# A change to a kernel

A Trainium2 kernel in raw Bass. Each change is traced through the code before it is run; then its result is given, and at the end why.

## The inputs

From the reference program:

~~~python
kernel_name = 'mk_gnn_preln_d2_gnn_r32_8db48f'
~~~

The reference program's inputs, by name, type and shape:

~~~text
x: float32 [625, 512]
src: int32 [10000]
dst: int32 [10000]
edge_type_3: int32 [10000]
node_type_3: int32 [625]
L0_gnn_W_rel: float32 [3, 512, 512]
L0_gnn_b_rel: float32 [3, 512]
L0_gnn_W_self: float32 [3, 512, 512]
L0_gnn_b_self: float32 [3, 512]
L1_gnn_W_qkv: float32 [1536, 512]
L1_gnn_b_qkv: float32 [1536]
L1_gnn_W_ff: float32 [512, 512]
L1_gnn_b_ff: float32 [512]
~~~

## The kernel

This version passes the check below. Parts that the changes do not touch are left out, as marked.

~~~python
from contextlib import ExitStack
import concourse.bass as bass
from concourse import mybir
F32 = mybir.dt.float32
F32R = mybir.dt.float32r
F16 = mybir.dt.float16
F8 = mybir.dt.float8e4
I32 = mybir.dt.int32
ALU = mybir.AluOpType
ACT = mybir.ActivationFunctionType
AX = mybir.AxisListType
P = 128
# ... lines 13 to 15 left out
def gnn_kernel(nc, x_d, src_d, dst_d, etype_d, ntype_d, wrel_d, brel_d, wself_d, bself_d,
               wqkv_d, bqkv_d, wff_d, bff_d, out_d):
    N, D = x_d.shape
    E = src_d.shape[0]
    R = wrel_d.shape[0]
    T = wself_d.shape[0]
    DK = 64
    H = D // DK
    KD = D // P
    NT = -(-N // P)
    NP = NT * P
    LAST = N - (NT - 1) * P
    EC = -(-E // P)
    ETAIL = E - (EC - 1) * P
    WIN = 32
    NW = NP // WIN
    G = 6
# ... lines 33 to 38 stand in the diff
            return ctx.enter_context(nc.sbuf_tensor(name, shape, dt))
        def sem(name):
            return ctx.enter_context(nc.semaphore(name))
        xs = sb("xs", [P, NT, D], F32)
        ident = sb("ident", [P, P], F32)
        ident16 = sb("ident16", [P, P], F16)
        b0 = sb("b0", [R + T, D], F32)
# ... lines 46 to 49 left out
        edge_keys = sb("edge_keys", [P, 2, 96], F32)
        ntype_i = sb("ntype_i", [NT, P], I32)
        ntype_f = sb("ntype_f", [NT, P], F32)
        type_mask = sb("type_mask", [P, NT, T], F32)
        mask6 = sb("mask6", [P, NT, R + T], F16)
        sel6 = sb("sel6", [P, R, R + T], F16)
        cnt6 = sb("cnt6", [R + T, NP], F32)
        bqkv_r = sb("bqkv_r", [3 * KD, P], F32)
        bqk = sb("bqk", [P, 2 * KD], F32)
# ... lines 59 to 62 left out
        win_c = sb("win_c", [NW, 4], F32)
        bounds = sb("bounds", [1, 3, 32], I32)
        bounds_f = sb("bounds_f", [1, 4, 32], F32)
# ... lines 66 to 71 stand in the diff
        denom = sb("denom", [P, NT, H], F32)
        recip = sb("recip", [P, 2, H], F32)
        norm = sb("norm", [P, 2, H], F32)
        Z_BYTES = 2 * KD * NP * 4
        W_BYTES = 2 * KD * D * 4
        RAW_BYTES = KD * D * 4
# ... lines 78 to 80 left out
        def place(name, offset, shape, dt):
            t = nc.alloc_sbuf_tensor_at(name, shape, dt, offset=arena0 + offset)
            return t
        o_z1, o_z0 = 0, Z_BYTES
        o_w = 2 * Z_BYTES
        o_raw = o_w + 2 * W_BYTES
        o_r4 = o_raw + 2 * RAW_BYTES + 2048
        o_ss = o_r4 + 4 * 4 * D * 2 * 4
        hT = place("hT", o_z1, [P, 2, KD, NP], F32R)
        zT = [place("zT_even", o_z0, [P, 2, KD, NP], F32R), place("zT_odd", o_z1, [P, 2, KD, NP], F32R)]
        h2T = place("h2T", o_z1, [P, 2, KD, NP], F32R)
        w_hl = [place(f"w_hl{i}", o_w + i * W_BYTES, [P, 2, KD, D], F32R) for i in range(2)]
        raw = [place(f"raw{i}", o_raw + i * RAW_BYTES, [P, KD, D], F32) for i in range(2)]
# ... lines 94 to 105 stand in the diff
        q_st = place("q_st", o_z0, [P, H, NP], F32R)
        k_hi = place("k_hi", o_z0 + 20480, [P, H, NP], F32R)
# ... lines 108 to 119 stand in the diff
        s_nodes = sem("s_nodes")
        s_x = sem("s_x")
        s_bias = sem("s_bias")
        s_raw = [sem("s_raw0"), sem("s_raw1")]
# ... lines 124 to 136 stand in the diff
        s_wlo = sem("s_wlo")
        s_unit = sem("s_unit")
        s_uhi = sem("s_uhi")
        s_ufree = sem("s_ufree")
        s_gemm = sem("s_gemm")
        s_acc = sem("s_acc")
        s_mc = sem("s_mc")
        s_ln = sem("s_ln")
        s_h16lo = sem("s_h16lo")
        s_mask = sem("s_mask")
        s_qk = sem("s_qk")
# ... lines 148 to 151 left out
        s_exp = sem("s_exp")
        s_tr = sem("s_tr")
# ... lines 154 to 162 left out
        s_ff = sem("s_ff")
        s_xb = sem("s_xb")
# ... lines 165 to 218 stand in the diff
            sp.wait_ge(s_fill, 3)
            for k, arr in enumerate((dst_d, etype_d, src_d)):
                k = (1, 2, 0)[k]
                sp.dma_start(edges_i[0:EC - 1, k, :],
                             arr[0:(EC - 1) * P].rearrange("(c p) -> c p", p=P)).then_inc(s_edges, 16)
                sp.dma_start(edges_i[EC - 1:EC, k, 0:ETAIL],
# ... lines 225 to 231 stand in the diff
                    w = wself_d[q].rearrange("(k p) n -> p k n", p=P)
                elif q < NWT:
# ... lines 234 to 246 left out
        def _(pool):
# ... lines 248 to 263 left out
            nc.gpsimd.iota(iota[:], [[1, R * NP]], base=0, channel_multiplier=0,
                           allow_small_or_imprecise_dtypes=True).then_inc(s_fill, 1)
            pool.wait_ge(s_fill, 7)
            nc.gpsimd.tensor_copy(ident16[:], ident[:]).then_inc(s_fill, 1)
            nc.gpsimd.memset(sel6[:], 0.0).then_inc(s_fill, 1)
            nc.gpsimd.memset(mask6[:], 0.0).then_inc(s_fill, 1)
            nc.gpsimd.memset(eps_c[:], EPS).then_inc(s_fill, 1)
# ... lines 271 to 280 stand in the diff
                pool.wait_ge(s_ln, n + 1)
# ... lines 282 to 294 stand in the diff
                        pool.wait_ge(s_kcl, 2 * a + hh)
                    nc.gpsimd.tensor_copy(k_lo[other:other + 64, 2 * a + hh, :],
                                          k_lo[me:me + 64, 2 * a + hh, :].bitcast(F32)).then_inc(s_kcl, 1)
# ... lines 298 to 304 left out
        def _(act):
# ... lines 306 to 313 left out
            act.dma_start(b0[0:R, :], brel_d).then_inc(s_bias, 16)
            act.dma_start(b0[R:R + T, :], bself_d).then_inc(s_bias, 16)
            act.dma_start(bqkv_r[:], bqkv_d.rearrange("(o p) -> o p", p=P)).then_inc(s_bias, 16)
            act.dma_start(bv_rows[:], bqkv_d[2 * D:3 * D].partition_broadcast(P)).then_inc(s_bias, 16)
# ... lines 318 to 327 stand in the diff
                nc.scalar.activation(rstd[:, layer, t0:t1, 0], mv[:, layer, t0:t1, 1], ACT.Sqrt,
                                     bias=eps_c[:]).then_inc(s_std, 1)
            def store_window(w):
                act.wait_ge(s_win, w + 1)
                nc.scalar.activation(adjT[:, :, :, w * WIN:(w + 1) * WIN],
                                     banks[:, w % 2, 0:NT * R * WIN].rearrange("p (t r i) -> p t r i", t=NT, r=R),
                                     ACT.Copy).then_inc(s_adj, 1)
# ... lines 335 to 343 stand in the diff
                    return
                act.wait_ge(s_unit, number[u] + 1)
# ... lines 346 to 352 stand in the diff
                                               bank(u).rearrange("p (k i) -> p k i", k=KD), ACT.Relu)
                elif kind == "z":
                    _, r, dt, half = u
                    ins = nc.scalar.activation(zT[r % 2][:, 0, dt, half * HALF:(half + 1) * HALF],
                                               bank(u)[:, 0:HALF], ACT.Copy)
                elif kind == "wt":
                    _, g, kt = u
                    if u == ("wt", 0, 0):
                        act.wait_ge(s_mask, len(m_units))
                    to = wqkvT[:, 0, kt, g * D:(g + 1) * D] if g < 3 else wffT[:, 0, kt, :]
# ... lines 363 to 390 stand in the diff
                    if n_ln >= 2:
                        act.wait_ge(s_mask, n_ln - 1)
# ... lines 393 to 401 left out
                unit_part(u)
                if u[0] == "k" and u[2] == 1:
# ... lines 404 to 410 stand in the diff
            for step in attention:
                kind, n = step
# ... lines 413 to 421 stand in the diff
                    act.wait_ge(s_tr, n + 1)
                    if 4 * n + 3 >= NT * H:
                        act.wait_ge(s_pv, (4 * n + 3 - NT * H) // (2 * NT) + 1)
# ... lines 425 to 439 left out
        def _(dve):
            links = [0]
            def chain(ins):
                links[0] += 1
                ins.then_inc(s_chain, 1)
                dve.wait_ge(s_chain, links[0])
            dve.wait_ge(s_edges, 96)
            dve.wait_ge(s_fill, 11)
            nc.vector.tensor_reduce(chunk_mm[:, 0:1], edges_i[:, 1, :], AX.X, ALU.min).then_inc(s_keys, 1)
            nc.vector.tensor_reduce(chunk_mm[:, 1:2], edges_i[:, 1, :], AX.X, ALU.max).then_inc(s_keys, 1)
            nc.vector.tensor_copy(edges_f[:, 0, :], edges_i[:, 0, :]).then_inc(s_keys, 1)
            nc.vector.scalar_tensor_tensor(out=edges_f[:, 1, :], in0=edges_i[:, 2, :], scalar=float(NP),
# ... lines 452 to 457 stand in the diff
            chain(nc.vector.tensor_scalar(cover[:, 0, :], low, win_iota[:, 1:2], None, ALU.is_lt))
            chain(nc.vector.scalar_tensor_tensor(out=cover[:, 1, :], in0=high, scalar=win_iota[:, 0:1],
                                                 in1=cover[:, 0, :], op0=ALU.is_ge, op1=ALU.mult))
            chain(nc.vector.tensor_tensor_reduce(cover[:, 2, :], cover[:, 1, :], c_iota[:, 0, :], 1.0, 0.0,
                                                 ALU.mult, ALU.max, win_c[:, 1:2]))
# ... lines 463 to 469 stand in the diff
            chain(nc.vector.scalar_tensor_tensor(out=bounds_f[:, 2, 0:NW], in0=bounds_f[:, 0, 0:NW], scalar=1.0,
                                                 in1=bounds_f[:, 1, 0:NW], op0=ALU.add, op1=ALU.max))
            chain(nc.vector.tensor_tensor(bounds_f[:, 3, 0:NW], bounds_f[:, 2, 0:NW], bounds_f[:, 0, 0:NW],
                                          ALU.subtract))
            chain(nc.vector.tensor_reduce(bounds_f[:, 3, 31:32], bounds_f[:, 3, 0:NW], AX.X, ALU.max))
            nc.vector.tensor_copy(bounds[:, 0, 0:NW], bounds_f[:, 0, 0:NW]).then_inc(s_keys, 1)
# ... lines 476 to 523 stand in the diff
                    nc.vector.tensor_tensor(
                        adjT_res[:, :, :, w * WIN:(w + 1) * WIN],
# ... lines 526 to 528 left out
            def unit_part(u):
# ... lines 530 to 534 left out
                if kind in ("hT", "h2T"):
                    it = u[1]
                    to = hT if kind == "hT" else h2T
# ... lines 538 to 540 left out
                    ).then_inc(s_ufree, 1)
                elif kind == "self":
# ... lines 543 to 548 stand in the diff
                        nc.vector.scalar_tensor_tensor(out=self_sum[:, it, :], in0=b, scalar=m,
                                                       in1=self_sum[:, it, :], op0=ALU.mult, op1=ALU.add
                                                       ).then_inc(s_ufree, 1)
                elif kind == "cnt":
                    half = u[1]
                    nc.vector.tensor_copy(cnt6[:, half * HALF:(half + 1) * HALF], b[0:R + T, 0:HALF]
                                          ).then_inc(s_ufree, 1)
                elif kind == "z":
                    _, r, dt, half = u
# ... lines 558 to 576 left out
                elif kind == "v":
                    jt = u[1]
                    dve.wait_ge(s_bias, 80)
                    nc.vector.tensor_tensor(v_sb[:, jt, :], b, bv_rows[:], ALU.add).then_inc(s_ufree, 1)
                elif kind == "q":
                    nc.vector.engine_nop().then_inc(s_ufree, 1)
                    if u[2] == 1:
                        split_q(u[1])
                else:
# ... lines 586 to 628 stand in the diff
                    chain(nc.vector.tensor_tensor(self_sum[:, it, :], banks[:, it, :], self_sum[:, it, :],
                                                  ALU.add))
                    chain(nc.vector.scalar_tensor_tensor(out=xs[:, it, :], in0=self_sum[:, it, :], scalar=0.0,
                                                         in1=xs[:, it, :], op0=ALU.max, op1=ALU.add))
                    statistics(1, it).then_inc(s_var, 1)
                    dve.wait_ge(s_std, 2 + it)
# ... lines 635 to 640 left out
            for step in attention:
                kind, n = step
                if kind == "smax":
# ... lines 644 to 654 stand in the diff
                    dve.wait_ge(s_tr, n + 1)
                    if 4 * n + 3 >= NT * H:
                        dve.wait_ge(s_pv, (4 * n + 3 - NT * H) // (2 * NT) + 1)
# ... lines 658 to 683 left out
        def _(pe):
            mm = nc.tensor.matmul
            PASSES = ((0, 0), (0, 1), (1, 0))
            pe.wait_ge(s_fill, 7)
            pe.wait_ge(s_keys, 2)
            for k in range(2):
# ... lines 690 to 724 stand in the diff
                turn(w, True)
                with pe.If(hi[w] > lo[w] + G):
                    with pe.Fori(lo[w] + G, hi[w], G):
                        turn(w, False)
                mm(banks[:, w % 2, 500:501], ident16[:], ident16[:, 0:1], start=False, stop=True,
                   skip_group_check=True).then_inc(s_win, 1)
            def take_bank(u):
                if number[u] >= 3:
                    pe.wait_ge(s_ufree, number[u] - 2)
            def unit(u):
                kind = u[0]
                take_bank(u)
                b = bank(u)
# ... lines 738 to 755 stand in the diff
                    cols = slice(half * HALF, (half + 1) * HALF)
# ... lines 757 to 763 stand in the diff
                        if a < z:
                            mm(b[0:R + T, a - half * HALF:z - half * HALF], mask6[:, it, :],
                               ident16[:, a - it * P:z - it * P], start=(a == half * HALF), stop=False,
                               skip_group_check=True)
# ... lines 768 to 793 left out
                elif kind == "m":
# ... lines 795 to 797 left out
                    def add(adj, pick, start, stop):
                        for n, (r, jt) in enumerate(pick):
                            rows = (jt - tiles[0]) * P
                            ins = mm(b[:, rows:rows + P], adj[:, jt, r, it * P:(it + 1) * P], ident16[:],
                                     start=(start and n == 0), stop=(stop and n == len(pick) - 1),
                                     skip_group_check=True)
# ... lines 804 to 808 left out
                elif kind == "wt":
                    _, g, kt = u
                    q = NWT + g
                    pe.wait_ge(s_raw[q % 2], 16 * (q // 2 + 1))
                    for o in range(4):
                        ins = nc.tensor.transpose(b[:, o * P:(o + 1) * P], raw[q % 2][:, o, kt * P:(kt + 1) * P],
                                                  ident[:])
# ... lines 816 to 822 stand in the diff
                        for pw, ph in PASSES:
                            ins = mm(b[:, 0:HALF], wqkvT[:, pw, kt, o:o + P],
# ... lines 825 to 831 left out
            def gemm(to, lhs, it, weights, c0, cn, start=True):
                n = 0
                for kt in range(KD):
                    for pl, pw in PASSES:
                        ins = mm(to, lhs[:, pl, kt, it * P:(it + 1) * P], weights[:, pw, kt, c0:c0 + cn],
                                 start=(start and n == 0), stop=(n == 3 * KD - 1), skip_group_check=True)
                        n += 1
# ... lines 839 to 863 stand in the diff
                if kind == "score":
                    it, h = divmod(n, H)
                    if n == 0:
                        pe.wait_ge(s_qk, 8 * KD)
# ... lines 868 to 877 left out
                elif kind == "turn":
                    pe.wait_ge(s_exp, n + 1)
                    if n == 0:
                        pe.wait_ge(s_ufree, len(ring))
                    for jt in range(NT):
                        s = n * NT + jt
                        f = s // 4
# ... lines 885 to 891 stand in the diff
                    it, a = divmod(n, KD)
                    f = ((2 * n + 2) * NT - 1) // 4
# ... lines 894 to 926 left out
    _, values = nc.values_load_multi_w_load_instructions(
        bounds[0:1, row, 0:nw], engines=(eng.engine,), min_val=0, max_val=last,
        skip_runtime_bounds_check_because="the vector engine clamped them")
# ... lines 930 to 932 left out
def kernel(**inputs):
# ... lines 934 to 938 left out
    for name in INPUTS:
        a = np.ascontiguousarray(inputs[name])
        arrays[f"in_{name}_dram"] = a
        args.append(nc.dram_tensor(f"in_{name}_dram", a.shape, mybir.dt.from_np(a.dtype), kind="ExternalInput").ap())
    shape = inputs["x"].shape
    args.append(nc.dram_tensor("out_0_dram", shape, F32, kind="ExternalOutput").ap())
# ... lines 945 to 947 left out
~~~

## The check

Each version is built for the chip and then run in the instruction-level simulator with its race detector on. The run must end, and the outputs must be finite and agree with the reference within bounds. A version can fail by a data race, a semaphore race, a deadlock, NaN or inf, wrong values, a read of memory that it has not written, or a refusal by the build. The simulator fills memory that was never written with NaN and refuses most reads of bytes that still belong to an earlier tile. The race detector takes semaphore waits and drains, with what follows from them, as order. Queue order serves between TensorE's matmuls and transposes, except in the row-tile case below; on another engine it does not order a compute instruction's write after an earlier compute instruction's read, whatever the distance. It also counts as data races, when nothing orders them, two engines on one PSUM bank and 32-partition quadrant, reads included; two matmuls from different row tiles of one tiling mode into one bank and quadrant; and two Pool instructions in which different Q7 cores both read or both write the same 16 partitions, the cores being counted from each operand's start partition. A wait on an engine's compute instruction covers its earlier compute instructions. Most reads of SBUF or PSUM bytes last written under another tensor's name are refused, padding included.

## Change 1, to the kernel above

~~~diff
--- before.py
+++ after.py
@@ -33,6 +33,7 @@
     HALF = NP // 2
     NWT = R + T
     SCALE = float(DK) ** -0.5
+    NS, NPR = 3, 6
     assert (N, D, E, R, T) == (625, 512, 10000, 3, 3)
     with ExitStack() as ctx:
         def sb(name, shape, dt):
@@ -66,6 +67,7 @@
         stats = sb("stats", [P, NT, 6], F32)
         mv = sb("mv", [P, 2, NT, 2], F32)
         rstd = sb("rstd", [P, 2, NT, 2], F32)
+        shift0 = sb("shift0", [P, NT], F32)
         eps_c = sb("eps_c", [P, 1], F32)
         mask_add = sb("mask_add", [P, NT, NP], F32)
         neg_max = sb("neg_max", [P, NT, H], F32)
@@ -94,12 +96,12 @@
         h16 = place("h16", o_r4, [P, 2, NT, D], F16)
         adjT = place("adjT", o_r4 + 10240, [P, NT, R, NP], F16)
         adjT_res = place("adjT_res", o_r4 + 29440, [P, NT, R, NP], F8)
-        src_hot = place("src_hot", o_r4 + 39040, [P, G, NP], F16)
-        dst_hot = place("dst_hot", o_r4 + 46720, [P, G, R, WIN], F16)
-        iota = place("iota", o_r4 + 47872, [P, R, NP], F16)
-        mcount = place("mcount", o_r4 + 51712, [P, 2, 512], F32)
-        edges_f = place("edges_f", o_r4 + 51712, [EC, 2, P], F32)
-        mlog = place("mlog", o_r4 + 55808, [P, 2, 512], F32)
+        src_hot = place("src_hot", o_r4 + 39040, [P, 2, G, NP], F16)
+        dst_hot = place("dst_hot", o_r4 + 54400, [P, 2, G, R * WIN], F16)
+        iota = place("iota", o_r4 + 56704, [P, R, NP], F16)
+        mcount = place("mcount", o_r4 + 39040, [P, 2, 512], F32)
+        edges_f = place("edges_f", o_r4 + 60544, [EC, 2, P], F32)
+        mlog = place("mlog", o_r4 + 43136, [P, 2, 512], F32)
         self_sum = place("self_sum", o_ss, [P, NT, D], F32)
         wqkvT = place("wqkvT", o_r4, [P, 2, KD, 3 * D], F32R)
         wffT = place("wffT", o_r4 + 49152, [P, 2, KD, D], F32R)
@@ -108,12 +110,12 @@
         k_lo = place("k_lo", o_z0 + 40960, [P, H, NP], F32R)
         v_sb = place("v_sb", o_z0 + 61440, [P, NT, D], F32)
         qk_f = place("qk_f", o_ss, [P, 2, NP], F32)
-        s_sb = place("s_sb", o_r4, [P, 2, NP], F32)
-        p_sb = place("p_sb", o_r4 + 5120, [P, 4, NP], F32)
-        pT = place("pT", o_r4 + 15360, [P, NT * H, P], F32)
-        msg_f = place("msg_f", o_r4 + 35840, [P, KD, P], F32)
-        r_sb = place("r_sb", o_r4 + 37888, [P, KD, P], F32)
-        msgT = place("msgT", o_r4 + 39936, [P, 2, 2, KD, P], F32R)
+        s_sb = place("s_sb", o_r4, [P, NS, NP], F32)
+        p_sb = place("p_sb", o_r4 + 7680, [P, NPR, NP], F32)
+        pT = place("pT", o_z1, [P, NT * H, P], F32)
+        msg_f = place("msg_f", o_r4 + 23040, [P, KD, P], F32)
+        r_sb = place("r_sb", o_r4 + 25088, [P, KD, P], F32)
+        msgT = place("msgT", o_r4 + 27136, [P, 2, 2, KD, P], F32R)
         banks = ctx.enter_context(nc.psum_tensor("banks", [P, 8, 512], F32))
         s_fill = sem("s_fill")
         s_edges = sem("s_edges")
@@ -124,13 +126,16 @@
         s_keys = sem("s_keys")
         s_prep = sem("s_prep")
         s_chain = sem("s_chain")
-        s_hot = sem("s_hot")
-        s_slot = sem("s_slot")
+        s_src = [sem("s_src0"), sem("s_src1")]
+        s_dst = [sem("s_dst0"), sem("s_dst1")]
+        s_slot = [sem("s_slot0"), sem("s_slot1")]
         s_win = sem("s_win")
         s_adj = sem("s_adj")
         s_res = sem("s_res")
         s_var = sem("s_var")
+        s_norm0 = sem("s_norm0")
         s_std = sem("s_std")
+        s_y0 = sem("s_y0")
         s_y = sem("s_y")
         s_h16hi = sem("s_h16hi")
         s_whi = sem("s_whi")
@@ -165,54 +170,62 @@
         s_x1 = sem("s_x1")
         s_fin = sem("s_fin")
         s_out = [sem("s_out0"), sem("s_out1")]
-        units = []
-        side = []
-        for it in range(NT):
-            units.append(("hT", it, 0))
-        for t in range(T):
-            for it in range(NT):
-                units.append(("self", t, it))
-        assert len(units) == NW
-        n_side = len(units)
-        units += [("cnt", half, 0) for half in range(2)]
+        side = {w: [] for w in range(NW)}
+        side[1] = [("hT", 0, 0), ("hT", 1, 0)]
+        side[2] = [("hT", 2, 0), ("hT", 3, 0)]
+        side[3] = [("hT", 4, 0), ("self", 0, 0)]
+        for n in range(1, T * NT):
+            side[3 + n].append(("self", n // NT, n % NT))
         def z_units(r):
             return [("z", r, dt, half) for dt in range(KD) for half in range(2)]
-        units += z_units(0) + z_units(1) + [("gemm", 0)] + z_units(2) + [("gemm", 1)]
-        units += [("m", it, part) for it in range(NT) for part in range(2)]
-        units += [("wt", g, kt) for g in range(3) for kt in range(KD)]
-        units += [("gemm", 2), ("ln", 0), ("ln", 1), ("wt", 3, 0), ("wt", 3, 1), ("h2T", 0, 0), ("ln", 2),
-                  ("wt", 3, 2), ("wt", 3, 3), ("h2T", 1, 0), ("ln", 3), ("v", 0, 0), ("h2T", 2, 0), ("ln", 4),
-                  ("v", 1, 0), ("h2T", 3, 0), ("v", 2, 0), ("h2T", 4, 0), ("v", 3, 0), ("v", 4, 0)]
-        units += [("q", a, half) for a in range(KD) for half in range(2)]
-        units += [("k", a, half) for a in range(KD) for half in range(2)]
-        schedule = units
-        ring = [u for u in units if u[0] not in ("gemm", "ln")]
+        schedule = [("cnt", half, 0) for half in range(2)] + z_units(0) + z_units(1)
+        for it in range(NT):
+            schedule += [("gemm", 0, it), ("m", it, 0), ("m", it, 1)]
+        schedule += z_units(2)
+        wt_units = [("wt", g, kt) for g in range(3) for kt in range(KD)]
+        for it in range(NT):
+            schedule += [("gemm", 1, it)] + wt_units[3 * it:3 * it + 3]
+        for it in range(NT):
+            schedule.append(("gemm", 2, it))
+            if it >= 2:
+                schedule.append(("h2T", it - 2, 0))
+            schedule.append(("ln", it))
+            if it < KD:
+                schedule.append(("wt", 3, it))
+        schedule += [("v", 0, 0), ("v", 1, 0), ("h2T", 3, 0), ("v", 2, 0), ("h2T", 4, 0), ("v", 3, 0), ("v", 4, 0)]
+        schedule += [("k", a, half) for a in range(KD) for half in range(2)]
+        schedule += [("q", a, half) for a in range(KD) for half in range(2)]
+        ring = [u for w in range(NW) for u in side[w]] + [u for u in schedule if u[0] not in ("gemm", "ln")]
         number = {u: n for n, u in enumerate(ring)}
         def bank(u):
             return banks[:, 5 + number[u] % 3, :]
+        def used_weights(eng, q):
+            if q < T:
+                eng.wait_ge(s_unit, number[("self", q, NT - 1)] + 1)
+            else:
+                eng.wait_ge(s_gemm, q - T + 1)
         act_units = [u for u in ring if u[0] in ("hT", "z", "wt", "h2T", "q", "k")]
         act_done = {u: n + 1 for n, u in enumerate(act_units)}
         m_units = [u for u in ring if u[0] == "m"]
         def m_cols(part):
             return (0, 4 * P) if part == 0 else (4 * P, P)
         attention = []
+        LAG = 3
         for m in range(NT * H + 8):
             if m < NT * H:
                 attention += [("score", m), ("smax", m), ("exp", m)]
-            if 0 <= m - 2 < NT * H:
-                attention.append(("turn", m - 2))
-                attention += [("fill", f) for f in range(NT * NT * H // 4)
-                              if (4 * f + 3) // NT == m - 2]
+            if 0 <= m - LAG < NT * H:
+                attention.append(("turn", m - LAG))
+                attention += [("fill", f) for f in range(NT * NT * H // 4) if (4 * f + 3) // NT == m - LAG]
             if m >= 10 and (m - 10) % H == 0 and (m - 10) // H < NT:
-                attention.append(("norm", (m - 10) // H))
-                attention.append(("rb", (m - 10) // H))
-            if m >= 5 and (m - 5) % 2 == 0 and (m - 5) // 2 < NT * KD:
-                attention.append(("pv", (m - 5) // 2))
-            if m >= 12 and (m - 12) % H == 0 and (m - 12) // H < NT:
-                attention.append(("msg", (m - 12) // H))
-            if m >= 13 and (m - 13) % H == 0 and (m - 13) // H < NT:
-                attention.append(("ff", (m - 13) // H))
-                attention.append(("out", (m - 13) // H))
+                attention += [("norm", (m - 10) // H), ("rb", (m - 10) // H)]
+            if m >= LAG + 3 and (m - LAG - 3) % 2 == 0 and (m - LAG - 3) // 2 < NT * KD:
+                attention.append(("pv", (m - LAG - 3) // 2))
+            if m >= LAG + 10 and (m - LAG - 10) % H == 0:
+                attention.append(("msg", (m - LAG - 10) // H))
+            if m >= LAG + 11 and (m - LAG - 11) % H == 0:
+                attention += [("ff", (m - LAG - 11) // H), ("out", (m - LAG - 11) // H)]
+        WINDOW_CHUNKS, BOUNDS, EDGE_KEYS, MASKS, BIASES = 6, 9, 10, 14, 16
         block = ctx.enter_context(nc.Block())
         @block.sync
         def _(sp):
@@ -225,7 +238,7 @@
                              arr[(EC - 1) * P:E].rearrange("(c p) -> c p", c=1)).then_inc(s_edges, 16)
             for q in range(NWT + 4):
                 if q >= 2 and q - 2 < NWT:
-                    sp.wait_ge(s_wlo, q - 1)
+                    sp.wait_ge(s_wlo, KD * (q - 1))
                 elif q >= 2:
                     sp.wait_ge(s_unit, number[("wt", q - 2 - NWT, KD - 1)] + 1)
                 if q < T:
@@ -271,10 +284,24 @@
             pool.wait_ge(s_fill, 14)
             for r in range(R):
                 nc.gpsimd.memset(sel6[:, r, r:r + 1], 1.0).then_inc(s_fill, 1)
-            for q in range(NWT):
+            def weights_lo(q, kt):
                 pool.wait_ge(s_whi, q + 1)
-                nc.gpsimd.tensor_tensor(w_hl[q % 2][:, 1], raw[q % 2][:], w_hl[q % 2][:, 0].bitcast(F32),
-                                        ALU.subtract).then_inc(s_wlo, 1)
+                nc.gpsimd.tensor_tensor(w_hl[q % 2][:, 1, kt], raw[q % 2][:, kt],
+                                        w_hl[q % 2][:, 0, kt].bitcast(F32), ALU.subtract).then_inc(s_wlo, 1)
+            pieces = {0: [(0, 0), (0, 1)], 1: [(0, 2), (0, 3)]}
+            for q, w0 in ((1, 2), (2, 9), (3, 14)):
+                for kt in range(KD):
+                    pieces[w0 + kt] = [(q, kt)]
+            for w in range(NW):
+                for q, kt in pieces.get(w, []):
+                    weights_lo(q, kt)
+                if w in (1, 2, 3, 4, 5):
+                    it = w - 1
+                    pool.wait_ge(s_h16hi, it + 1)
+                    nc.gpsimd.tensor_tensor(h16[:, 1, it, :], self_sum[:, it, :], h16[:, 0, it, :], ALU.subtract
+                                            ).then_inc(s_h16lo, 1)
+            for kt in range(KD):
+                weights_lo(4, kt)
             for n, u in enumerate(m_units):
                 _, it, part = u
                 c0, cn = m_cols(part)
@@ -282,13 +309,15 @@
                 pool.wait_ge(s_ufree, number[u] + 1)
                 nc.gpsimd.tensor_tensor(mask_add[:, it, c0:c0 + cn], mask_add[:, it, c0:c0 + cn],
                                         mlog[:, n % 2, 0:cn], ALU.subtract).then_inc(s_mask, 1)
+            for kt in range(KD):
+                weights_lo(5, kt)
             for it in range(NT):
                 pool.wait_ge(s_bias, 80)
-                pool.wait_ge(s_y, NT + it + 1)
+                pool.wait_ge(s_y, it + 1)
                 nc.gpsimd.tensor_tensor(xs[:, it, :], xs[:, it, :], bff_rows[:], ALU.add).then_inc(s_xb, 1)
             pool.wait_ge(s_xb, NT)
             for a in range(KD):
-                pool.wait_ge(s_qk, 4 * KD + 4 * (a + 1))
+                pool.wait_ge(s_qk, 4 * (a + 1))
                 for hh in range(2):
                     me, other = 64 * hh, 64 - 64 * hh
                     if a or hh:
@@ -318,10 +347,8 @@
             act.dma_start(bff_rows[:], bff_d.partition_broadcast(P)).then_inc(s_bias, 16)
             def weights_hi(q):
                 act.wait_ge(s_raw[q % 2], 16 * (q // 2 + 1))
-                if q - 2 >= T:
-                    act.wait_ge(s_gemm, q - 2 - T + 1)
-                elif q >= 2:
-                    act.wait_ge(s_unit, number[("self", q - 2, NT - 1)] + 1)
+                if q >= 2:
+                    used_weights(act, q - 2)
                 nc.scalar.activation(w_hl[q % 2][:, 0], raw[q % 2][:], ACT.Copy).then_inc(s_whi, 1)
             def standard_deviation(layer, t0, t1, count):
                 act.wait_ge(s_var, count)
@@ -335,9 +362,13 @@
             weights_hi(0)
             act.wait_ge(s_fill, 19)
             standard_deviation(0, 0, NT, 1)
-            for it in range(NT):
-                act.wait_ge(s_y, it + 1)
-                nc.scalar.activation(h16[:, 0, it, :], self_sum[:, it, :], ACT.Relu).then_inc(s_h16hi, 1)
+            act.wait_ge(s_norm0, 1)
+            def rows0(it):
+                how = dict(bias=shift0[:, it:it + 1], scale=rstd[:, 0, it, 1:2])
+                nc.scalar.activation(self_sum[:, it, :], xs[:, it, :], ACT.Relu, **how).then_inc(s_y0, 1)
+                nc.scalar.activation(h16[:, 0, it, :], xs[:, it, :], ACT.Relu, **how).then_inc(s_h16hi, 1)
+            for it in range(2):
+                rows0(it)
             def unit_part(u):
                 kind = u[0]
                 if kind not in ("hT", "z", "wt", "h2T", "q", "k"):
@@ -346,7 +377,7 @@
                 if kind == "hT":
                     it = u[1]
                     ins = nc.scalar.activation(hT[:, 0, :, it * P:(it + 1) * P],
-                                               bank(u).rearrange("p (k i) -> p k i", k=KD), ACT.Relu)
+                                               bank(u).rearrange("p (k i) -> p k i", k=KD), ACT.Copy)
                 elif kind == "h2T":
                     it = u[1]
                     ins = nc.scalar.activation(h2T[:, 0, :, it * P:(it + 1) * P],
@@ -363,28 +394,29 @@
                     ins = nc.scalar.activation(to, bank(u), ACT.Copy)
                 else:
                     _, a, half = u
-                    n = a if kind == "q" else KD + a
+                    n = a if kind == "k" else KD + a
                     if n == 0:
-                        act.wait_ge(s_keys, 14)
+                        act.wait_ge(s_keys, BIASES)
                     if n >= 2:
                         act.wait_ge(s_qk, 4 * (n - 1))
                     ins = nc.scalar.activation(qk_f[:, n % 2, half * HALF:(half + 1) * HALF], bank(u)[:, 0:HALF],
                                                ACT.Identity, bias=bqk[:, n:n + 1],
                                                scale=-SCALE if kind == "q" else 1.0)
                 ins.then_inc(s_uhi, 1)
-            w_at = {2: 1, 11: 2, 15: 3}
+            w_at = {3: 1, 8: 2, 13: 3, 18: 4}
             for w in range(NW):
                 store_window(w)
+                if w < 3:
+                    rows0(2 + w)
+                if w >= 1:
+                    for u in side[w - 1]:
+                        unit_part(u)
                 if w in w_at:
                     weights_hi(w_at[w])
-                if w >= 1:
-                    unit_part(ring[w - 1])
-            unit_part(ring[NW - 1])
-            pending = {("z", 1, 0, 0): 4, ("z", 2, 0, 0): 5}
             n_ln = 0
-            for u in schedule[n_side:]:
-                if u in pending:
-                    weights_hi(pending[u])
+            for u in schedule:
+                if u == ("z", 2, 0, 0):
+                    weights_hi(5)
                 if u[0] == "m":
                     cn = m_cols(u[2])[1]
                     act.wait_ge(s_mc, n_ln + 1)
@@ -404,7 +436,7 @@
                     a = u[1]
                     for hh in range(2):
                         me, other = 64 * hh, 64 - 64 * hh
-                        act.wait_ge(s_qk, 4 * KD + 4 * a + hh + 1)
+                        act.wait_ge(s_qk, 4 * a + hh + 1)
                         nc.scalar.activation(k_hi[other:other + 64, 2 * a + hh, :],
                                              k_hi[me:me + 64, 2 * a + hh, :].bitcast(F32), ACT.Copy
                                              ).then_inc(s_kcp, 1)
@@ -413,9 +445,9 @@
                 if kind == "exp":
                     it, h = divmod(n, H)
                     act.wait_ge(s_smax, n + 1)
-                    if n >= 4:
-                        act.wait_ge(s_tr, -(-(n - 3) * NT // 4))
-                    nc.scalar.activation(p_sb[:, n % 4, :], s_sb[:, n % 2, :], ACT.Exp, scale=-1.0,
+                    if n >= NPR:
+                        act.wait_ge(s_tr, -(-(n - NPR + 1) * NT // 4))
+                    nc.scalar.activation(p_sb[:, n % NPR, :], s_sb[:, n % NS, :], ACT.Exp, scale=-1.0,
                                          bias=neg_max[:, it, h:h + 1],
                                          accum_out=denom[:, it, h:h + 1]).then_inc(s_exp, 1)
                 elif kind == "fill" and n % 2 == 0:
@@ -452,6 +484,14 @@
                                            in1=edges_i[:, 1, :], op0=ALU.mult, op1=ALU.add).then_inc(s_keys, 1)
             dve.wait_ge(s_nodes, 32)
             nc.vector.tensor_copy(ntype_f[:], ntype_i[:]).then_inc(s_keys, 1)
+            def statistics(layer, it):
+                chain(nc.vector.bn_stats(stats[:, it, :], xs[:, it, :]))
+                return nc.vector.bn_aggr(mv[:, layer, it, :], stats[:, it, :])
+            def normalise(layer, it, to):
+                nc.vector.tensor_scalar(to, xs[:, it, :], mv[:, layer, it, 0:1], rstd[:, layer, it, 1:2],
+                                        ALU.subtract, ALU.mult).then_inc(s_y, 1)
+            dve.wait_ge(s_x, 32)
+            statistics(0, 0)
             dve.wait_ge(s_prep, 1)
             low = banks[0:NW, 2, 0:EC]
             high = banks[0:NW, 2, EC:2 * EC]
@@ -463,7 +503,9 @@
             chain(nc.vector.tensor_tensor_reduce(cover[:, 2, :], cover[:, 1, :], c_iota[:, 1, :], 1.0, 0.0,
                                                  ALU.mult, ALU.max, win_c[:, 0:1]))
             chain(nc.vector.tensor_scalar(win_c[:, 0:1], win_c[:, 0:1], -1.0, float(EC), ALU.mult, ALU.add))
-            nc.vector.tensor_scalar(win_c[:, 2:3], win_c[:, 0:1], float(EC - 1), None, ALU.min).then_inc(s_keys, 1)
+            nc.vector.tensor_scalar(win_c[:, 2:3], win_c[:, 0:1], float(EC - 1), None, ALU.min
+                                    ).then_inc(s_keys, 1)
+            statistics(0, 1)
             dve.wait_ge(s_prep, 2)
             brow = banks[0:1, 3, 0:2 * NW]
             chain(nc.vector.tensor_copy(bounds_f[:, 0:2, 0:NW], brow.rearrange("p (b w) -> p b w", b=2)))
@@ -476,48 +518,50 @@
             nc.vector.tensor_copy(bounds[:, 1, 0:NW], bounds_f[:, 2, 0:NW]).then_inc(s_keys, 1)
             nc.vector.tensor_copy(bounds[:, 2, 0:1], bounds_f[:, 3, 31:32]).then_inc(s_keys, 1)
             dve.wait_ge(s_prep, 3)
-            chain(nc.vector.tensor_copy(edge_keys[:, :, 0:EC],
-                                        banks[:, 4, 0:2 * EC].rearrange("p (k c) -> p k c", k=2)))
-            for t in range(T):
-                nc.vector.tensor_scalar(type_mask[:, :, t], banks[:, 4, 160:160 + NT], float(t), None,
-                                        ALU.is_equal).then_inc(s_keys, 1)
-            nc.vector.tensor_scalar(bqk[:, 0:KD], banks[:, 4, 176:176 + KD], -SCALE, None, ALU.mult
-                                    ).then_inc(s_keys, 1)
-            nc.vector.tensor_copy(bqk[:, KD:2 * KD], banks[:, 4, 176 + KD:176 + 2 * KD]).then_inc(s_keys, 1)
-            dve.wait_ge(s_fill, 19)
-            dve.wait_ge(s_keys, 12)
-            nc.vector.tensor_copy(mask6[:, :, R:R + T], type_mask[:]).then_inc(s_keys, 1)
-            def statistics(layer, it):
-                chain(nc.vector.bn_stats(stats[:, it, :], xs[:, it, :]))
-                return nc.vector.bn_aggr(mv[:, layer, it, :], stats[:, it, :])
-            def normalise(layer, it, to):
-                nc.vector.tensor_scalar(to, xs[:, it, :], mv[:, layer, it, 0:1], rstd[:, layer, it, 1:2],
-                                        ALU.subtract, ALU.mult).then_inc(s_y, 1)
-            dve.wait_ge(s_x, 32)
-            for it in range(NT):
+            nc.vector.tensor_copy(edge_keys[:, :, 0:EC], banks[:, 4, 0:2 * EC].rearrange("p (k c) -> p k c", k=2)
+                                  ).then_inc(s_keys, 1)
+            for it in range(2, NT):
                 ins = statistics(0, it)
             ins.then_inc(s_var, 1)
-            dve.wait_ge(s_std, 1)
-            chain(nc.vector.reciprocal(rstd[:, 0, :, 1], rstd[:, 0, :, 0]))
-            for it in range(NT):
-                normalise(0, it, self_sum[:, it, :])
+            def masks():
+                for t in range(T):
+                    nc.vector.tensor_scalar(type_mask[:, :, t], banks[:, 4, 160:160 + NT], float(t), None,
+                                            ALU.is_equal).then_inc(s_keys, 1)
+                dve.wait_ge(s_fill, 19)
+                dve.wait_ge(s_keys, MASKS - 1)
+                nc.vector.tensor_copy(mask6[:, :, R:R + T], type_mask[:]).then_inc(s_keys, 1)
+            def biases():
+                dve.wait_ge(s_prep, 4)
+                nc.vector.tensor_copy(bqk[:, 0:KD], banks[:, 2, 176 + KD:176 + 2 * KD]).then_inc(s_keys, 1)
+                nc.vector.tensor_scalar(bqk[:, KD:2 * KD], banks[:, 2, 176:176 + KD], -SCALE, None, ALU.mult
+                                        ).then_inc(s_keys, 1)
+            def factors0():
+                dve.wait_ge(s_std, 1)
+                chain(nc.vector.reciprocal(rstd[:, 0, :, 1], rstd[:, 0, :, 0]))
+                nc.vector.scalar_tensor_tensor(out=shift0[:], in0=mv[:, 0, :, 0], scalar=-1.0, in1=rstd[:, 0, :, 1],
+                                               op0=ALU.mult, op1=ALU.mult).then_inc(s_norm0, 1)
             lo = load_bounds(dve, nc, bounds, 0, NW, EC)
             hi = load_bounds(dve, nc, bounds, 1, NW, EC)
             widest = dve.value_load(bounds[0:1, 2, 0:1], min_val=1, max_val=EC)
-            asked = dve.alloc_register()
-            dve.reg_mov(asked, G // 2)
+            asked = [dve.alloc_register(name=f"asked_dve_{i}") for i in range(2)]
+            for par in range(2):
+                dve.reg_mov(asked[par], G // 2)
             def one_hots(w):
+                par = w % 2
                 with dve.Fori(lo[w], hi[w], G) as c:
                     for k in range(G):
                         if k % (G // 2) == 0:
-                            dve.wait_ge(s_slot, dve.snap(asked, min_val=1, max_val=1 << 20))
-                            dve.reg_add(asked, asked, G // 2)
-                        nc.vector.tensor_scalar(src_hot[:, k, :], iota[:, 0, :],
+                            dve.wait_ge(s_slot[par], dve.snap(asked[par], min_val=1, max_val=1 << 20))
+                            dve.reg_add(asked[par], asked[par], G // 2)
+                            g, n = slice(k, k + G // 2), G // 2
+                            nc.vector.tensor_tensor(
+                                dst_hot[:, par, g].rearrange("p g (r i) -> p g r i", r=R),
+                                iota[:, :, w * WIN:(w + 1) * WIN].unsqueeze(1).broadcast_to([P, n, R, WIN]),
+                                edge_keys[:, 1, bass.ds(c + k, n)].unsqueeze(2).unsqueeze(3)
+                                .broadcast_to([P, n, R, WIN]), ALU.is_equal).then_inc(s_dst[par], n)
+                        nc.vector.tensor_scalar(src_hot[:, par, k, :], iota[:, 0, :],
                                                 edge_keys[:, 0, bass.ds(c + k, 1)], None, ALU.is_equal
-                                                ).then_inc(s_hot, 1)
-                        nc.vector.tensor_scalar(dst_hot[:, k, :, :], iota[:, :, w * WIN:(w + 1) * WIN],
-                                                edge_keys[:, 1, bass.ds(c + k, 1)], None, ALU.is_equal
-                                                ).then_inc(s_hot, 1)
+                                                ).then_inc(s_src[par], 1)
             def residual(w):
                 dve.wait_ge(s_adj, w + 1)
                 with dve.If(widest > EXACT16 // P):
@@ -543,6 +587,7 @@
                     _, t, it = u
                     m = type_mask[:, it, t:t + 1]
                     if t == 0:
+                        dve.wait_ge(s_h16lo, it + 1)
                         nc.vector.tensor_scalar(self_sum[:, it, :], b, m, None, ALU.mult).then_inc(s_ufree, 1)
                     else:
                         dve.wait_ge(s_ufree, number[("self", t - 1, it)] + 1)
@@ -586,43 +631,45 @@
                     nc.vector.engine_nop().then_inc(s_ufree, 1)
                     if u[2] == 1:
                         split_k(u[1])
-            def h16_lo(it):
-                dve.wait_ge(s_h16hi, it + 1)
-                nc.vector.scalar_tensor_tensor(out=h16[:, 1, it, :], in0=self_sum[:, it, :], scalar=0.0,
-                                               in1=h16[:, 0, it, :], op0=ALU.max, op1=ALU.subtract
-                                               ).then_inc(s_h16lo, 1)
             def split_q(a):
-                f = qk_f[:, a % 2, :]
+                f = qk_f[:, (KD + a) % 2, :]
                 for hh in range(2):
                     me = 64 * hh
                     nc.vector.tensor_copy(q_st[me:me + 64, 2 * a + hh, :], f[me:me + 64]).then_inc(s_qk, 1)
                 for hh in range(2):
                     me, other = 64 * hh, 64 - 64 * hh
-                    dve.wait_ge(s_qk, 4 * a + hh + 1)
+                    dve.wait_ge(s_qk, 4 * (KD + a) + hh + 1)
                     nc.vector.tensor_tensor(q_st[other:other + 64, 2 * a + hh, :], f[me:me + 64],
                                             q_st[me:me + 64, 2 * a + hh, :].bitcast(F32), ALU.subtract
                                             ).then_inc(s_qk, 1)
             def split_k(a):
-                f = qk_f[:, (KD + a) % 2, :]
+                f = qk_f[:, a % 2, :]
                 for hh in range(2):
                     me = 64 * hh
                     nc.vector.tensor_copy(k_hi[me:me + 64, 2 * a + hh, :], f[me:me + 64]).then_inc(s_qk, 1)
                 for hh in range(2):
                     me = 64 * hh
-                    dve.wait_ge(s_qk, 4 * (KD + a) + hh + 1)
+                    dve.wait_ge(s_qk, 4 * a + hh + 1)
                     nc.vector.tensor_tensor(k_lo[me:me + 64, 2 * a + hh, :], f[me:me + 64],
                                             k_hi[me:me + 64, 2 * a + hh, :].bitcast(F32), ALU.subtract
                                             ).then_inc(s_qk, 1)
+            dve.wait_ge(s_keys, EDGE_KEYS)
+            dve.wait_ge(s_fill, 12)
             for w in range(NW):
                 one_hots(w)
+                if w == 0:
+                    factors0()
+                if w == 1:
+                    masks()
+                if w == 3:
+                    biases()
                 if w >= 1:
                     residual(w - 1)
-                    unit_part(ring[w - 1])
-                    if w - 1 < NT:
-                        h16_lo(w - 1)
+                    for u in side[w - 1]:
+                        unit_part(u)
             residual(NW - 1)
-            unit_part(ring[NW - 1])
-            for u in schedule[n_side:]:
+            assert not side[NW - 1]
+            for u in schedule:
                 if u[0] == "ln":
                     it = u[1]
                     dve.wait_ge(s_acc, it + 1)
@@ -644,11 +691,11 @@
                     it, h = divmod(n, H)
                     dve.wait_ge(s_sc, n + 1)
                     dve.wait_ge(s_mask, 2 * (it + 1))
-                    if n >= 2:
-                        dve.wait_ge(s_exp, n - 1)
+                    if n >= NS:
+                        dve.wait_ge(s_exp, n - NS + 1)
                     c = 2 * (n % 2)
                     nc.vector.tensor_tensor_reduce(
-                        s_sb[:, n % 2, :].rearrange("p (a j) -> p a j", a=2), banks[:, c:c + 2, 0:HALF],
+                        s_sb[:, n % NS, :].rearrange("p (a j) -> p a j", a=2), banks[:, c:c + 2, 0:HALF],
                         mask_add[:, it, :].rearrange("p (a j) -> p a j", a=2), 1.0, 3.0e38, ALU.add, ALU.min,
                         neg_max[:, it, h:h + 1]).then_inc(s_smax, 1)
                 elif kind == "fill" and n % 2 == 1:
@@ -690,35 +737,36 @@
                 ins = mm(banks[0:NW, 2, k * EC:(k + 1) * EC], chunk_mm[:, k:k + 1].broadcast_to([EC, NW]),
                          ident[0:EC, 0:EC], start=(k == 0), stop=True, skip_group_check=True)
             ins.then_inc(s_prep, 1)
-            pe.wait_ge(s_keys, 6)
+            pe.wait_ge(s_keys, WINDOW_CHUNKS)
             for k, col in enumerate((2, 1)):
                 ins = mm(banks[0:1, 3, k * NW:(k + 1) * NW], win_c[:, col:col + 1], ident[0:NW, 0:NW],
                          start=(k == 0), stop=True, skip_group_check=True)
             ins.then_inc(s_prep, 1)
             for k in range(2):
                 nc.tensor.transpose(banks[:, 4, k * EC:(k + 1) * EC], edges_f[:, k, :], ident[0:EC, 0:EC])
-            nc.tensor.transpose(banks[:, 4, 160:160 + NT], ntype_f[:], ident[0:NT, 0:NT])
-            pe.wait_ge(s_bias, 80)
-            nc.tensor.transpose(banks[:, 4, 176:176 + 3 * KD], bqkv_r[:], ident[0:3 * KD, 0:3 * KD]
-                                ).then_inc(s_prep, 1)
-            pe.wait_ge(s_keys, 9)
+            nc.tensor.transpose(banks[:, 4, 160:160 + NT], ntype_f[:], ident[0:NT, 0:NT]).then_inc(s_prep, 1)
+            pe.wait_ge(s_keys, BOUNDS)
+            pe.wait_ge(s_fill, 19)
             lo = load_bounds(pe, nc, bounds, 0, NW, EC)
             hi = load_bounds(pe, nc, bounds, 1, NW, EC)
             widest = pe.value_load(bounds[0:1, 2, 0:1], min_val=1, max_val=EC)
-            pe.sem_inc(s_slot, G)
-            filled = pe.alloc_register()
-            pe.reg_mov(filled, G)
+            filled = [pe.alloc_register(name=f"filled_pe_{i}") for i in range(2)]
+            for par in range(2):
+                pe.sem_inc(s_slot[par], G)
+                pe.reg_mov(filled[par], G // 2)
             def turn(w, first):
+                par = w % 2
                 for k in range(G):
                     if k % (G // 2) == 0:
-                        pe.wait_ge(s_hot, pe.snap(filled, min_val=1, max_val=1 << 20))
-                        pe.reg_add(filled, filled, G)
+                        count = pe.snap(filled[par], min_val=1, max_val=1 << 20)
+                        pe.wait_ge(s_src[par], count)
+                        pe.wait_ge(s_dst[par], count)
+                        pe.reg_add(filled[par], filled[par], G // 2)
                     for jt in range(NT):
                         ins = mm(banks[:, w % 2, jt * R * WIN:(jt + 1) * R * WIN],
-                                 src_hot[:, k, jt * P:(jt + 1) * P],
-                                 dst_hot[:, k, :, :].rearrange("p r i -> p (r i)"),
+                                 src_hot[:, par, k, jt * P:(jt + 1) * P], dst_hot[:, par, k, :],
                                  start=(first and k == 0 and jt == 0), stop=True, skip_group_check=True)
-                    ins.then_inc(s_slot, 1)
+                    ins.then_inc(s_slot[par], 1)
             def window(w):
                 if w >= 2:
                     pe.wait_ge(s_res, w - 1)
@@ -738,18 +786,19 @@
                 if kind in ("hT", "h2T"):
                     it = u[1]
                     if kind == "hT":
-                        pe.wait_ge(s_y, it + 1)
+                        pe.wait_ge(s_y0, it + 1)
                         rows = self_sum[:, it, :]
                     else:
-                        pe.wait_ge(s_y, NT + it + 1)
+                        pe.wait_ge(s_y, it + 1)
                         rows = ybuf[:, it % 2, :]
                     for kt in range(KD):
                         ins = nc.tensor.transpose(b[:, kt * P:(kt + 1) * P], rows[:, kt * P:(kt + 1) * P], ident[:])
                 elif kind == "self":
                     _, t, it = u
                     if it == 0:
-                        pe.wait_ge(s_wlo, t + 1)
-                        pe.wait_ge(s_ufree, NT)
+                        pe.wait_ge(s_wlo, KD * (t + 1))
+                    if t == 0:
+                        pe.wait_ge(s_ufree, number[("hT", it, 0)] + 1)
                     ins = gemm(b, hT, it, w_hl[t % 2], 0, D)
                 elif kind == "cnt":
                     half = u[1]
@@ -757,7 +806,7 @@
                     if half == 0:
                         pe.wait_ge(s_adj, NW)
                         pe.wait_ge(s_res, NW)
-                        pe.wait_ge(s_keys, 15)
+                        pe.wait_ge(s_keys, MASKS)
                         pe.wait_ge(s_fill, 19)
                     for it in range(NT):
                         a, z = max(it * P, half * HALF), min((it + 1) * P, (half + 1) * HALF)
@@ -816,7 +865,7 @@
                 elif kind in ("q", "k"):
                     _, a, half = u
                     o = (0 if kind == "q" else D) + a * P
-                    if u == ("q", 0, 0):
+                    if u == ("k", 0, 0):
                         pe.wait_ge(s_ufree, number[("h2T", NT - 1, 0)] + 1)
                     n = 0
                     for kt in range(KD):
@@ -839,25 +888,29 @@
                 return ins
             for w in range(NW):
                 window(w)
-                unit(ring[w])
-            for u in schedule[n_side:]:
+                for u in side[w]:
+                    unit(u)
+                if w == 1:
+                    pe.wait_ge(s_bias, 80)
+                    nc.tensor.transpose(banks[:, 2, 176:176 + 3 * KD], bqkv_r[:], ident[0:3 * KD, 0:3 * KD]
+                                        ).then_inc(s_prep, 1)
+            for u in schedule:
                 if u[0] == "ln":
                     continue
                 if u[0] != "gemm":
                     unit(u)
                     continue
-                r = u[1]
-                pe.wait_ge(s_wlo, T + r + 1)
-                pe.wait_ge(s_ufree, number[("z", r, KD - 1, 1)] + 1)
-                for it in range(NT):
-                    if r == 0:
-                        pe.wait_ge(s_ufree, number[("cnt", 1, 0)] + 1)
-                        mm(banks[:, it, :], cnt6[:, it * P:(it + 1) * P], b0[:], start=True, stop=False,
-                           skip_group_check=True)
-                    ins = gemm(banks[:, it, :], zT[r % 2], it, w_hl[(T + r) % 2], 0, D, start=False)
-                    if r == R - 1:
-                        ins.then_inc(s_acc, 1)
-                if r < R - 1:
+                _, r, it = u
+                if it == 0:
+                    pe.wait_ge(s_wlo, KD * (T + r + 1))
+                    pe.wait_ge(s_ufree, number[("z", r, KD - 1, 1)] + 1)
+                if r == 0:
+                    mm(banks[:, it, :], cnt6[:, it * P:(it + 1) * P], b0[:], start=True, stop=False,
+                       skip_group_check=True)
+                ins = gemm(banks[:, it, :], zT[r % 2], it, w_hl[(T + r) % 2], 0, D, start=False)
+                if r == R - 1:
+                    ins.then_inc(s_acc, 1)
+                elif it == NT - 1:
                     ins.then_inc(s_gemm, 1)
             for step in attention:
                 kind, n = step
@@ -885,7 +938,7 @@
                         if s % 4 == 0 and f >= 2:
                             pe.wait_ge(s_pta if f % 2 == 0 else s_ptd, f // 2)
                         ins = nc.tensor.transpose(banks[:, 5 + f % 2, (s % 4) * P:(s % 4 + 1) * P],
-                                                  p_sb[:, n % 4, jt * P:(jt + 1) * P], ident[:])
+                                                  p_sb[:, n % NPR, jt * P:(jt + 1) * P], ident[:])
                         if s % 4 == 3:
                             ins.then_inc(s_tr, 1)
                 elif kind == "pv":
~~~

### Trace

1. Hunks in order.
- NS=3, NPR=6; new `shift0`.
- Arena: `src_hot`/`dst_hot` doubled, `iota`, `edges_f`, `mcount`, `mlog` moved; `pT` to `o_z1`; `s_sb`, `p_sb` deeper.
- Semaphores `s_src`, `s_dst`, `s_slot` per parity; `s_norm0`, `s_y0`.
- `side`, `schedule`, `ring` and `attention` rebuilt; k before q; LAG 3.
- SP: `s_wlo` counts times KD.
- Pool: low weights per kt, low half of `h16`.
- ACT: `rows0`, `w_at`, exp waits.
- DVE: early statistics, `masks`, `biases`, `factors0`, grouped `dst_hot`.
- PE: bqkv transpose into bank 2, parity counters, gemm per tile.

2. Arena from `o_r4`: `h16` 0–10240, `adjT` to 29440, `adjT_res` to 39040, `src_hot` 2·6·640·2 = 15360 to 54400, `dst_hot` 2304 to 56704, `iota` 3840 to 60544, `edges_f` 1024 to 61568, inside the 65536 of the region. `mcount` 39040–43136 and `mlog` to 47232 reuse `src_hot`. Their first writes follow m units, which PE issues after every window. Does `wqkvT` (0–49152) now overwrite a live `mlog`? ACT has `if u == ("wt", 0, 0): act.wait_ge(s_mask, len(m_units))`, which covers Pool's last `mlog` read. The DVE lines for the low plane, 24576–49152, are left out; `wt` is in `act_units`, so the low half needs the ACT half first.

3. Do `h16` and `adjT` die before wt? `z_units(2)` and all m precede `("gemm", 1, 0)` in PE order, and ACT waits `s_unit` for wt. Matmuls complete in order, as the Trainium skill's TensorE page states. `edges_f` overlaps only `wffT`, whose wt 3 is far later.

4. `pT` spans 0–20480, the bytes of `h2T`. Last `h2T` reads are the q units. The first fill waits `s_tr`, behind PE's turn 0, itself behind all ring units. `p_sb` 7680–23040, `msg_f` to 25088, `r_sb` to 27136, `msgT` to 35328: disjoint, over dead `wqkvT`.

5. `s_keys` counts: 1–2 chunk_mm, 3–4 edges_f, 5 ntype_f, 6 win_c (WINDOW_CHUNKS), 7–9 bounds (BOUNDS), 10 edge_keys (EDGE_KEYS), 11–13 type masks, 14 mask6 (MASKS), 15–16 bqk (BIASES). All constants agree.

6. DVE's `load_bounds` comes before `dve.wait_ge(s_keys, EDGE_KEYS)`, and the old wait for 12 is gone. Is `bounds` read unordered on the same engine? `for it in range(2, NT): ins = statistics(0, it)` lies between, and each call has a `chain` wait on a `bn_stats` issued after the bounds copies. That wait covers earlier DVE instructions. Ordered.

7. `dve.wait_ge(s_fill, 12)`: does it cover `iota`? Total 19 less three sel6 columns is 16; eps_c 16, mask6 15, sel6 14 (matching Pool's `wait_ge(s_fill, 14)`), ident16 13, so iota is 12. Other fills are at most 11, which DVE awaits before anything.

8. Layer-0 factors: the last `bn_aggr` increments `s_var`; ACT's Sqrt follows; DVE waits `s_std` 1, chains the reciprocal, writes `shift0`, increments `s_norm0`. ACT waits it before `rows0`. `max(0, x*rstd - mean*rstd)` is the old value, so hT's Copy replaces Relu correctly. DVE reaches `factors0` after `one_hots(0)`, which needs only PE window 0, which needs nothing from ACT. No cycle.

9. Hot slots, parity 0: PE adds 6 to `s_slot[0]`; DVE waits 3, then 6, then 9, met after PE's k=0,1,2. `s_dst` rises 3 per half, `s_src` by ones; PE waits both at 3, 6, 9. Windows 0, 2, ..., 18 carry the registers on. Each counter has one incrementing engine in order after the PE seed. `dst_hot` is rewritten only after all three slots of its half are released.

10. Legality of the grouped `tensor_tensor`: shapes [128,3,3,32], steps (0,640,1) and (1,0,0), three free dims. The skill's DVE page gives three 3-D patterns for this instruction. Key columns end at 78+6 = 84 under 96. `then_inc(s_dst[par], n)` adds 3 from a compute instruction; the Trainium skill's overview says compute semaphores go by 1. Whether the builder refuses 3 is not shown; some risk remains.

11. Side units: side[1]=0,1; side[2]=2,3; side[3]=4,5; then one each to side[17]. Unit 3 needs `s_ufree` 1: DVE frees unit 0 in w=2 after `residual(1)`, ACT after `store_window(2)`; PE window 2 is already done. Unit 5 needs 3, freed in w=3 likewise. Pool at w=2 awaits `s_whi` 2 from ACT w=3, which needs PE window 3; that needs only `s_res` 2. DVE self(0,1) at w=5 then gets `s_h16lo` 2. The chain moves.

12. `self_sum` at t=0: DVE waits `s_h16lo`, so Pool's read is over; the hT transposes precede self on PE. Pool waits `s_h16hi`, which covers the earlier `self_sum` write on ACT.

13. Weights: q=2 at w=8 waits self(0,4), side[7]; q=3 at 13 waits side[12]; q=4 at 18 waits side[17]; q=5 waits `s_gemm` 1. `s_wlo` 4, 8, 12, 16, 20, 24 match SP and PE. SP's q=7 needs 24, after the m loop; PE meets wt 1 during gemm 1, after ACT's `weights_hi(5)`. No cycle.

14. Bank 2: the bqkv transpose at w=1 follows `s_keys` 6, after DVE's low/high reads; `biases` waits `s_prep` 4. PE's gemm into banks 2 and 4 follows z units freed by DVE. Gemm 0 lost its cnt wait, but `number[("z", 0, KD-1, 1)]` exceeds cnt's number.

15. k first: `n = a`, bias columns swapped to match, `s_qk` counts 4a+hh+1 and 4(KD+a)+hh+1 agree, and the `h2T` wait moved to `("k", 0, 0)`. `k_hi`/`k_lo` lie over `w_hl` and raw0, dead after gemm 2 and wt 2; `v_sb` over raw1, dead after wt 3, which precedes v.

16. Attention: smax n waits `s_exp` n-2, freeing slot n-3. Exp 6 waits `s_tr` ceil(5/4)=2, slots to 7, in turn 1, issued at step 4. pv 0 at step 6 needs fill 2 from turn 2 at step 5; pv 19 at 44 needs fill 49 from turn 39 at 42. Fill 10 at step 11 needs pv 0. msg runs at 13..45, ff at 14..46, below 48. The rb and pv bodies are left out.

17. Layer 1: `s_y` counts from 1 in h2T and Pool; h2T(it-2) precedes ln(it), so the two `ybuf` slots hold.

18. No fault is found. The riskiest access is `bounds` read on DVE, closed by the `statistics` chain wait; next the `mlog` overlay, closed by the `s_mask` wait. The increment of 3 and the unseen attention lines leave doubt. The forecast is a pass.

Verdict before the run: it passes the check (chance of passing: 78 in 100).

### Result

The version passed the check.

## Why change 1 passed

A near version failed with a data race:

~~~text
PsumBankConflict: PSUM bank conflict (core 0): PE WRITE(banks) and the earlier DVE READ(banks) both use PSUM bank 4, partitions 0-31, and nothing orders them: the earlier instruction is DVE instruction #52 and engine PE is only synchronized with DVE instructions through #49.
Prior Instruction I-1065 : DVE TensorScalarPtr out=[dt.float32@type_mask_set+2:[[15, 128], [3, 5]]] in=[dt.float32@banks_set+2208:[[4096, 128], [1, 5]], 2] op0=AluOpType.is_equal reverse0=False op1=AluOpType.bypass reverse1=False apply_transpose=False is_tensor_scalar_addr=False is_scalar_tensor_tensor=False is_tensor_tensor_scan=False negate_second_output=False  update:S[s_keys]++1
[cut]
~~~

From that version to this one:

~~~diff
--- before.py
+++ after.py
@@ -533,6 +533,6 @@
             def biases():
                 dve.wait_ge(s_prep, 4)
-                nc.vector.tensor_copy(bqk[:, 0:KD], banks[:, 4, 176 + KD:176 + 2 * KD]).then_inc(s_keys, 1)
-                nc.vector.tensor_scalar(bqk[:, KD:2 * KD], banks[:, 4, 176:176 + KD], -SCALE, None, ALU.mult
+                nc.vector.tensor_copy(bqk[:, 0:KD], banks[:, 2, 176 + KD:176 + 2 * KD]).then_inc(s_keys, 1)
+                nc.vector.tensor_scalar(bqk[:, KD:2 * KD], banks[:, 2, 176:176 + KD], -SCALE, None, ALU.mult
                                         ).then_inc(s_keys, 1)
             def factors0():
@@ -893,5 +893,5 @@
                 if w == 1:
                     pe.wait_ge(s_bias, 80)
-                    nc.tensor.transpose(banks[:, 4, 176:176 + 3 * KD], bqkv_r[:], ident[0:3 * KD, 0:3 * KD]
+                    nc.tensor.transpose(banks[:, 2, 176:176 + 3 * KD], bqkv_r[:], ident[0:3 * KD, 0:3 * KD]
                                         ).then_inc(s_prep, 1)
             for u in schedule:
~~~

The easiest break is the late bias transpose. PE issues it after `window(1)`, outside the old `s_prep` chain. In this version it writes `banks[:, 2, 176:176 + 3 * KD]`. Bank 2 was last read by DVE through `low` and `high`; PE has passed `pe.wait_ge(s_keys, WINDOW_CHUNKS)`, which follows those reads. `biases()` waits `dve.wait_ge(s_prep, 4)`, and PE's next write of bank 2, gemm 0 of tile 2, comes behind z units whose `s_ufree` DVE increments later.

The near version put the same transpose in bank 4. DVE runs `masks()` after `one_hots(1)`, reading bank 4 from element 2048 + 160 = 2208, the offset in the message; `type_mask_set+2` is the mask for t = 2. PE's window-1 waits cover the one-hots, which precede `masks()`. Its wait for MASKS comes only at cnt, so nothing orders the write after the reads. The columns differ (160–164 against 176 on), but the rule, in the message and in the Trainium skill's PSUM page, goes by bank and quadrant.

In the kernel before the change, the transpose stood before `s_prep` 3, which DVE awaited before every read of bank 4.

The trace in hindsight. The forecast was right. Step 14 decided it: the transpose in bank 2 follows `s_keys` 6, and `biases` waits `s_prep` 4. It did not set the bank against the `masks()` reads of bank 4, the hazard that the near run shows, and step 18 ranked `bounds` and `mlog` as riskiest instead.

Step 11 is false in "that needs only `s_res` 2": PE's window 3 also waits `s_src[1]` and `s_dst[1]`, and stands behind `side[2]`, whose unit 3 waits `s_ufree` 1 and `s_y0` 4. The conclusion survives.

Steps 7, 16 and 17 rested partly on left-out lines. The result settles step 10's doubt for the build and simulator: an increment of 3 is accepted. The Trainium skill's "by 1" for compute semaphores remains untested on a chip.

To carry over. When a PE write to PSUM is moved later, list the other engines' remaining reads and writes of that whole bank, other columns included, and find what orders each against the write.
